# Start-up rescheduling in the fused LM tower kernel: scratch for the weight-remainder test, placement of its squares and reduction, transpose order while the tables are built, and out-projection chunking for the first block

A Trainium2 kernel in raw Bass, reviewed for correctness before it was run.

## The reference

~~~python
import numpy as np
import jax
import jax.numpy as jnp
def _softmax(x, axis=-1):
    return jax.nn.softmax(x, axis=axis)
def _gelu(x):
    return jax.nn.gelu(x, approximate=True)
def _silu(x):
    return jax.nn.silu(x)
def _sigmoid(x):
    return jax.nn.sigmoid(x)
def _layernorm(x, axis=-1, eps=1e-05):
    m = jnp.mean(x, axis=axis, keepdims=True)
    v = jnp.var(x, axis=axis, keepdims=True)
    return (x - m) / jnp.sqrt(v + eps)
def _scatter_add(tgt, idx, src, axis=0):
    return tgt.at[idx].add(src)
def _segment_sum(src, seg, n):
    return jax.ops.segment_sum(src, seg, n)
kernel_name = 'mk_lm_tower_d1_tok_ids2048_r4_62442b'
def setup_inputs(seed: int=0):
    np.random.seed(seed)
    _w = jnp.asarray
    def _rec_inputs():
        import jax
        import jax.numpy as jnp
        _rk = jax.random.key(seed)
        x = jax.random.randint(jax.random.fold_in(_rk, 1), (32, 256), 0, 128, jnp.int32)
        return x
    x = _rec_inputs()
    def _L0_tok_setup():
        import jax, jax.numpy as jnp
        import numpy as np
        VOCAB = 128
        D_VIS = 512
        D_TXT = 512
        EPS = 1e-06
        VOCAB_OFFSET = 0
        def rms_norm(x, weight, eps):
            xf = x.astype(jnp.float32)
            var = jnp.mean(xf * xf, axis=-1, keepdims=True)
            normed = xf * jax.lax.rsqrt(var + eps)
            if weight is not None:
                normed = normed * weight.astype(jnp.float32)
            return normed.astype(x.dtype)
        key = jax.random.key(seed)
        k_ids, k_emb, k_w, k_proj = jax.random.split(key, 4)
        input_ids = jax.random.randint(k_ids, (8, 1024), 0, VOCAB, dtype=jnp.int64)
        emb_table = jax.random.normal(k_emb, (VOCAB, D_VIS), dtype=jnp.float32) * 0.02
        norm_weight = jnp.ones((D_VIS,), dtype=jnp.float32) + 0.01 * jax.random.normal(k_w, (D_VIS,), dtype=jnp.float32)
        proj_weight = jax.random.normal(k_proj, (D_TXT, D_VIS), dtype=jnp.float32) * 0.02
        return {'input_ids': input_ids, 'emb_table': emb_table, 'norm_weight': norm_weight, 'proj_weight': proj_weight}
    _L0_tok_all = _L0_tok_setup()
    _L0_tok_in = {k: v for k, v in _L0_tok_all.items() if k in ('emb_table', 'norm_weight', 'proj_weight')}
    del _L0_tok_all
    def _L0_attn_setup():
        import jax, jax.numpy as jnp
        import numpy as np
        from jax import lax
        B, T, D_MODEL = (4, 512, 512)
        EXPAND, D_CONV = (2, 4)
        D_INNER = D_MODEL * EXPAND
        def _forward(x, w_in, w_out, conv_w, conv_b, D):
            x_proj = jnp.einsum('btc,dc->btd', x, w_in)
            xi, gate = jnp.split(x_proj, 2, axis=-1)
            xc = jnp.transpose(xi, (0, 2, 1))
            xc = lax.conv_general_dilated(xc, conv_w, window_strides=(1,), padding=[(D_CONV - 1, 0)], dimension_numbers=('NCH', 'OIH', 'NCH'), feature_group_count=D_INNER) + conv_b[None, :, None]
            xc = jnp.transpose(xc, (0, 2, 1))
            h = jax.nn.silu(xc) * D[None, None, :] * jax.nn.silu(gate)
            return jnp.einsum('btd,cd->btc', h, w_out)
        key = jax.random.key(seed)
        ks = jax.random.split(key, 5)
        x = jax.random.normal(ks[0], (B, T, D_MODEL), dtype=jnp.float32)
        w_in = jax.random.normal(ks[1], (2 * D_INNER, D_MODEL), dtype=jnp.float32) * D_MODEL ** (-0.5)
        w_out = jax.random.normal(ks[2], (D_MODEL, D_INNER), dtype=jnp.float32) * D_INNER ** (-0.5)
        conv_w = jax.random.normal(ks[3], (D_INNER, 1, D_CONV), dtype=jnp.float32) * D_CONV ** (-0.5)
        conv_b = jax.random.normal(ks[4], (D_INNER,), dtype=jnp.float32) * 0.02
        D = jnp.ones((D_INNER,), dtype=jnp.float32)
        return {'x': x, 'w_in': w_in, 'w_out': w_out, 'conv_w': conv_w, 'conv_b': conv_b, 'D': D}
    _L0_attn_all = _L0_attn_setup()
    _L0_attn_in = {k: v for k, v in _L0_attn_all.items() if k in ('w_in', 'w_out', 'conv_w', 'conv_b', 'D')}
    del _L0_attn_all
    def _L0_ffn_setup():
        import jax, jax.numpy as jnp
        import numpy as np
        D_MODEL = 512
        D_FF = 2048
        BATCH = 4
        SEQ = 512
        MAX_EXP = 4
        NUM_BITS = 8
        C_CHUNKS = 2
        SCALE = 0.1
        def _pow2_ternary(key, out_dim, in_dim, max_exp):
            k1, k2 = jax.random.split(key)
            t = jax.random.randint(k1, (out_dim, in_dim), -1, 2).astype(jnp.float32)
            e = jax.random.randint(k2, (out_dim, in_dim), 0, max_exp + 1).astype(jnp.float32)
            return t * jnp.exp2(-e)
        def _lookup_act(h):
            total_bits = NUM_BITS * C_CHUNKS
            qmax = 2 ** (total_bits - 1) - 1
            qmin = -2 ** (total_bits - 1)
            q = jnp.clip(jnp.round(h / SCALE), qmin, qmax)
            return jax.nn.gelu(q * SCALE)
        key = jax.random.key(seed)
        kx, k1, k2 = jax.random.split(key, 3)
        x = jax.random.normal(kx, (BATCH, SEQ, D_MODEL), dtype=jnp.float32)
        W1 = _pow2_ternary(k1, D_FF, D_MODEL, MAX_EXP)
        W2 = _pow2_ternary(k2, D_MODEL, D_FF, MAX_EXP)
        return {'x': x, 'W1': W1, 'W2': W2}
    _L0_ffn_all = _L0_ffn_setup()
    _L0_ffn_in = {k: v for k, v in _L0_ffn_all.items() if k in ('W1', 'W2')}
    del _L0_ffn_all
    return {'x': x, 'L0_tok_emb_table': _L0_tok_in['emb_table'], 'L0_tok_norm_weight': _L0_tok_in['norm_weight'], 'L0_tok_proj_weight': _L0_tok_in['proj_weight'], 'L0_attn_w_in': _L0_attn_in['w_in'], 'L0_attn_w_out': _L0_attn_in['w_out'], 'L0_attn_conv_w': _L0_attn_in['conv_w'], 'L0_attn_conv_b': _L0_attn_in['conv_b'], 'L0_attn_D': _L0_attn_in['D'], 'L0_ffn_W1': _L0_ffn_in['W1'], 'L0_ffn_W2': _L0_ffn_in['W2']}
def reference(x, L0_tok_emb_table, L0_tok_norm_weight, L0_tok_proj_weight, L0_attn_w_in, L0_attn_w_out, L0_attn_conv_w, L0_attn_conv_b, L0_attn_D, L0_ffn_W1, L0_ffn_W2):
    import jax
    import jax.numpy as jnp
    def _L0_tok_ref(input_ids, emb_table, norm_weight, proj_weight):
        import jax, jax.numpy as jnp
        import numpy as np
        VOCAB = 128
        D_VIS = 512
        D_TXT = 512
        EPS = 1e-06
        VOCAB_OFFSET = 0
        def rms_norm(x, weight, eps):
            xf = x.astype(jnp.float32)
            var = jnp.mean(xf * xf, axis=-1, keepdims=True)
            normed = xf * jax.lax.rsqrt(var + eps)
            if weight is not None:
                normed = normed * weight.astype(jnp.float32)
            return normed.astype(x.dtype)
        hard_emb = emb_table[input_ids - VOCAB_OFFSET]
        hard_emb_norm = rms_norm(hard_emb, norm_weight, EPS)
        proj = jnp.einsum('bsd,ed->bse', hard_emb_norm, proj_weight)
        return rms_norm(proj, None, EPS)
    def _L0_attn_ref(x, w_in, w_out, conv_w, conv_b, D):
        import jax, jax.numpy as jnp
        import numpy as np
        from jax import lax
        B, T, D_MODEL = (4, 512, 512)
        EXPAND, D_CONV = (2, 4)
        D_INNER = D_MODEL * EXPAND
        def _forward(x, w_in, w_out, conv_w, conv_b, D):
            x_proj = jnp.einsum('btc,dc->btd', x, w_in)
            xi, gate = jnp.split(x_proj, 2, axis=-1)
            xc = jnp.transpose(xi, (0, 2, 1))
            xc = lax.conv_general_dilated(xc, conv_w, window_strides=(1,), padding=[(D_CONV - 1, 0)], dimension_numbers=('NCH', 'OIH', 'NCH'), feature_group_count=D_INNER) + conv_b[None, :, None]
            xc = jnp.transpose(xc, (0, 2, 1))
            h = jax.nn.silu(xc) * D[None, None, :] * jax.nn.silu(gate)
            return jnp.einsum('btd,cd->btc', h, w_out)
        return _forward(x, w_in, w_out, conv_w, conv_b, D)
    def _L0_ffn_ref(x, W1, W2):
        import jax, jax.numpy as jnp
        import numpy as np
        D_MODEL = 512
        D_FF = 2048
        BATCH = 4
        SEQ = 512
        MAX_EXP = 4
        NUM_BITS = 8
        C_CHUNKS = 2
        SCALE = 0.1
        def _pow2_ternary(key, out_dim, in_dim, max_exp):
            k1, k2 = jax.random.split(key)
            t = jax.random.randint(k1, (out_dim, in_dim), -1, 2).astype(jnp.float32)
            e = jax.random.randint(k2, (out_dim, in_dim), 0, max_exp + 1).astype(jnp.float32)
            return t * jnp.exp2(-e)
        def _lookup_act(h):
            total_bits = NUM_BITS * C_CHUNKS
            qmax = 2 ** (total_bits - 1) - 1
            qmin = -2 ** (total_bits - 1)
            q = jnp.clip(jnp.round(h / SCALE), qmin, qmax)
            return jax.nn.gelu(q * SCALE)
        h = jnp.einsum('bsd,fd->bsf', x, W1)
        a = _lookup_act(h)
        return jnp.einsum('bsf,df->bsd', a, W2)
    h = _L0_tok_ref(x, L0_tok_emb_table, L0_tok_norm_weight, L0_tok_proj_weight)
    h = h + _L0_attn_ref(_layernorm(h, axis=-1), L0_attn_w_in, L0_attn_w_out, L0_attn_conv_w, L0_attn_conv_b, L0_attn_D)
    h = h + _L0_ffn_ref(_layernorm(h, axis=-1), L0_ffn_W1, L0_ffn_W2)
    return h
_drawn_inputs = setup_inputs
def setup_inputs(seed=0):
    import zlib
    import numpy as np
    out = dict(_drawn_inputs(seed))
    spreads = {'L0_attn_D': (1.0, 0.2)}
    factors = {'L0_tok_norm_weight': 5.09, 'L0_attn_conv_b': 7.399}
    for name, (base, spread) in spreads.items():
        noise = np.random.default_rng([zlib.crc32(name.encode()), seed]).standard_normal(out[name].shape)
        drawn = base * np.exp(spread * noise) if base else spread * noise
        out[name] = jnp.asarray(drawn.astype(out[name].dtype))
    for name, factor in factors.items():
        out[name] = (out[name] * factor).astype(out[name].dtype)
    return out
~~~

## The kernel before

This version passed the check below.

~~~python
import concourse.bass as bass
from concourse import mybir
from contextlib import ExitStack
def lm_tower(nc, x, emb_table, norm_weight, proj_weight, w_in, w_out, conv_w, conv_b, skip_d, w1, w2, out):
    f32, f16 = mybir.dt.float32, mybir.dt.float16
    i16, i32, u32 = mybir.dt.int16, mybir.dt.int32, mybir.dt.uint32
    ALU = mybir.AluOpType
    ACT = mybir.ActivationFunctionType
    AX = mybir.AxisListType
    MAXOP = bass.bass_isa.ReduceOp.max
    P = 128
    SEQS, T = x.shape
    V, DM = emb_table.shape
    DI = w_out.shape[1]
    FF = w1.shape[0]
    TAPS = conv_w.shape[2]
    TOK = SEQS * T
    BT = 512
    NB = TOK // BT
    SB = BT // T
    TT = BT // P
    KD = DM // P
    KI = DI // P
    KF = FF // P
    NP = KF // 2
    last_tap = TAPS - 1
    FFN_UP = KF
    STEPS = FFN_UP + 4 * (TT - 1)
    GATHER_AFTER = [0, 3, 6, 9, 13, 17, 20, 23]
    chunk_at = {i: c for c, i in enumerate(GATHER_AFTER)}
    S_W = 64.0
    S_XI = 64.0
    S_H = 16.0
    S_XN = 256.0
    QUANT = 10.0
    EPS_RMS, EPS_LN = 1e-6, 1e-5
    ids = x.rearrange("s t -> (s t)")
    ids_by_tile = x.rearrange("s (t p) -> (s t) p", p=P)
    out_rows = out.rearrange("s t d -> (s t) d")
    ctx = ExitStack()
    with ctx:
        def sb(name, shape, dt):
            return ctx.enter_context(nc.sbuf_tensor(name, shape, dt))
        def ps(name, shape, dt):
            return ctx.enter_context(nc.psum_tensor(name, shape, dt))
        def sem(name):
            return ctx.enter_context(nc.semaphore(name))
        w1t = sb("w1t", [P, 2, KD, FF], f16)
        w2t = sb("w2t", [P, 2, KF, DM], f16)
        wot = sb("wot", [P, 2, KI, DM], f16)
        xi_tab = sb("xi_tab", [P, 2, DI], f16)
        gate_tab = sb("gate_tab", [P, 2, DI], f16)
        tok_rows = nc.dram_tensor("tok_rows", (V, DM), f32, kind="Internal").ap()
        ids_all = sb("ids_all", [P, TOK // P], u32)
        ids_blk = sb("ids_blk", [P, TT], u32)
        resid = sb("resid", [P, TT, DM], f32)
        ids_bc = sb("ids_bc", [P, BT], i32)
        onehot = sb("onehot", [P, BT], f16)
        z = sb("z", [P, 4, SB, T], f32)
        th = sb("th", [P, 2, BT], f32)
        h_t = sb("h_t", [P, 2, KI, BT], f16)
        h1 = sb("h1", [P, 2 * TT, DM], f32)
        xn = sb("xn", [P, 2, DM], f32)
        xn_t = sb("xn_t", [P, 2, KD, BT], f16)
        quant = sb("quant", [P, 2, 2, BT], i16)
        act32 = sb("act32", [P, 2, 2, BT], f32)
        a_t = sb("a_t", [P, 2, KF, BT], f16)
        out_sb = sb("out_sb", [P, 2, DM], f32)
        ident = sb("ident", [P, P], f32)
        row_id = sb("row_id", [P, 1], i32)
        row_id_f = sb("row_id_f", [P, 1], f32)
        minus_half = sb("minus_half", [P, 1], f32)
        eps_ln = sb("eps_ln", [P, 1], f32)
        cw_raw = sb("cw_raw", [P, KI, TAPS], f32)
        cw = sb("cw", [P, KI, TAPS], f32)
        cb = sb("cb", [P, KI], f32)
        bn = sb("bn", [P, TT, 6], f32)
        mv = sb("mv", [P, TT, 2], f32)
        veps = sb("veps", [P, TT], f32)
        rstd = sb("rstd", [P, TT], f32)
        tab_ss = sb("tab_ss", [P, 3], f32)
        tab_ve = sb("tab_ve", [P, 3], f32)
        tab_rs = sb("tab_rs", [P, 3], f32)
        tab_bn = sb("tab_bn", [P, 6], f32)
        tab_mv = sb("tab_mv", [P, 2], f32)
        low_sq = sb("low_sq", [P, KI], f32)
        low_all = sb("low_all", [P, KI], f32)
        low_max = sb("low_max", [P, 1], f32)
        low_flag = sb("low_flag", [P, 1], i32)
        stage = a_t[:, :, :, :].rearrange("p s k t -> p (s k t)").bitcast(f32).rearrange("p (s u c) -> p s u c", s=4, c=DM)
        embn, tok, tokn = (act32[:, i // 2, i % 2, :] for i in range(3))
        emb, nw_bc = out_sb[:, 0, :], out_sb[:, 1, :]
        d_bc = quant[:, :, :, :].rearrange("p s k t -> p (s k t)").bitcast(f32).rearrange("p (s c) -> p s c", c=DM)
        emb_t = act32[:, 1, 1, :].rearrange("p (k v) -> p k v", k=KD)
        tokn_t = h1[:, 0, :].rearrange("p (k v) -> p k v", k=KD)
        square = h1[:, 1, :]
        ids_raw = h1[0:TOK // P, 2, 0:P].bitcast(i32)
        ids_f = h1[0:TOK // P, 3, 0:P]
        squares = xn_t[:, 0, :, :]
        tmp_h = h_t[:, :, :, :].rearrange("p s k t -> p (s k t)").bitcast(f32).rearrange("p (s c) -> p s c", c=DM)
        proj_t = tmp_h[:, 0:4, :]
        gate_th = tmp_h[:, 4:6, :]
        gate32 = tmp_h[:, 6:8, :]
        win_t = w2t[:, :, :, :].rearrange("p s k c -> p (s k c)").bitcast(f32).rearrange("p (k f) -> p k f", k=KD)
        pf = [ps(f"pf{i}", [P, 2, BT], f32) for i in range(2)]
        px = ps("px", [P, SB, T], f32)
        pg = ps("pg", [P, BT], f32)
        py = [ps(f"py{i}", [P, DM], f32) for i in range(2)]
        quarter = [pf[i // 2][:, i % 2, :] for i in range(4)]
        px_flat = px[:, :, :].rearrange("p s t -> p (s t)")
        tab_bank = [px_flat, pg[:, :], py[0][:, :], py[1][:, :]]
        mix_bank = [py[1], py[0]]
        mix_bank0 = [py[1], py[0]] + [pf[1][:, j, :] for j in range(2)]
        consts_done = sem("consts_done")
        small_in = sem("small_in")
        staged = [sem(f"staged{i}") for i in range(4)]
        unit_ready = sem("unit_ready")
        unit_hi = sem("unit_hi")
        unit_lo = sem("unit_lo")
        tab_a = sem("tab_a")
        tab_v = sem("tab_v")
        tab_g = sem("tab_g")
        tab_p = sem("tab_p")
        gate_hi_done = sem("gate_hi_done")
        gate_lo_done = sem("gate_lo_done")
        low_squared = sem("low_squared")
        low_reduced = sem("low_reduced")
        low_known = sem("low_known")
        ids_loaded = sem("ids_loaded")
        onehot_ready = sem("onehot_ready")
        x_ready = sem("x_ready")
        g_ready = sem("g_ready")
        z_begun = sem("z_begun")
        tap_added = sem("tap_added")
        z_done = sem("z_done")
        tanh_done = sem("tanh_done")
        u_done = sem("u_done")
        h_done = sem("h_done")
        h_hi_done = sem("h_hi_done")
        h_lo_done = sem("h_lo_done")
        ids_staged = sem("ids_staged")
        ids_turned = sem("ids_turned")
        rows_stored = sem("rows_stored")
        gathered = [sem(f"gathered{t}") for t in range(TT)]
        y_ready = sem("y_ready")
        h1_done = sem("h1_done")
        bn_done = sem("bn_done")
        var_done = sem("var_done")
        veps_done = sem("veps_done")
        rstd_done = sem("rstd_done")
        xn_done = sem("xn_done")
        xn_turned = sem("xn_turned")
        xn_hi_done = sem("xn_hi_done")
        xn_lo_done = sem("xn_lo_done")
        f1_ready = sem("f1_ready")
        quant_done = sem("quant_done")
        gelu_done = sem("gelu_done")
        a_lo_done = sem("a_lo_done")
        f2_ready = sem("f2_ready")
        out_done = sem("out_done")
        out_slot_dma = [sem("out_slot_dma0"), sem("out_slot_dma1")]
        block = ctx.enter_context(nc.Block())
        PROJ0, WIN0 = 0, 4
        WOUT0 = WIN0 + 2 * DI // P
        W10 = WOUT0 + TT * (DI // DM)
        W20 = W10 + FF // P
        UNITS = W20 + TT * (FF // DM)
        QUADS = (UNITS - W10) // 4
        LOW_IN_CONV = 6
        def quad_rows(w, i):
            return w[i * 4 * P:(i + 1) * 4 * P, :].rearrange("(u p) c -> p u c", p=P)
        def quad_cols(w, i):
            return w[:, i * DM:(i + 1) * DM].rearrange("(u p) c -> p u c", p=P)
        def ffn_quad(part, c):
            if c < FF // DM:
                return w1t[:, part, :, c * DM:(c + 1) * DM]
            g = c - FF // DM
            return w2t[:, part, 4 * g:4 * g + 4, :]
        def ffn_unit_bank(c, r):
            return tab_bank[r - 2] if c == QUADS - 1 and r >= 2 else quarter[r % 2]
        def ffn_tile(part, c, r):
            return ffn_quad(part, c)[:, :, r * P:(r + 1) * P]
        @block.sync
        def _(sp):
            sp.dma_start(emb, emb_table).then_inc(out_slot_dma[0], 16)
            quads = [quad_rows(proj_weight, 0)]
            quads += [quad_rows(w_in, i) for i in range(2 * DI // DM)]
            quads += [quad_cols(w_out, i) for i in range(DI // DM)]
            quads += [quad_rows(w1, i) for i in range(FF // DM)]
            quads += [quad_cols(w2, i) for i in range(FF // DM)]
            for n, quad in enumerate(quads):
                if n == 7:
                    sp.wait_ge(tab_a, 4)
                    sp.dma_start(tok_rows, tok).then_inc(rows_stored, 16)
                if n >= 4:
                    sp.wait_ge(unit_ready, 4 * (n - 3))
                sp.dma_start(stage[:, n % 4, :, :], quad).then_inc(staged[n % 4], 16)
                if n == 0:
                    sp.dma_start(nw_bc, norm_weight.partition_broadcast(P)).then_inc(out_slot_dma[1], 16)
                    sp.dma_start(ids_raw, ids_by_tile).then_inc(ids_staged, 16)
                if n == 3:
                    sp.dma_start(ids_bc[:, :], ids[0:BT].partition_broadcast(P)).then_inc(ids_loaded, 16)
                    sp.dma_start(d_bc, skip_d.rearrange("(k c) -> k c", k=2).partition_broadcast(P)).then_inc(small_in, 16)
                    sp.dma_start(cw_raw[:, :, :], conv_w.rearrange("(k p) o t -> p k (o t)", p=P)).then_inc(small_in, 16)
                    sp.dma_start(cb[:, :], conv_b.rearrange("(k p) -> p k", p=P), allow_slow_non_contiguous=True).then_inc(small_in, 16)
            sp.wait_ge(onehot_ready, 1)
            sp.dma_start(ids_bc[:, :], ids[BT:2 * BT].partition_broadcast(P)).then_inc(ids_loaded, 16)
            def store(b):
                for t in range(TT):
                    sp.wait_ge(out_done, TT * b + t + 1)
                    sp.dma_start(out_rows[bass.ds(b * BT + t * P, P), :], out_sb[:, t % 2, :]).then_inc(out_slot_dma[t % 2], 16)
            with sp.Fori(0, NB - 2) as b:
                sp.wait_ge(onehot_ready, b + 2)
                sp.dma_start(ids_bc[:, :], ids[bass.ds((b + 2) * BT, BT)].partition_broadcast(P)).then_inc(ids_loaded, 16)
                store(b)
            store(NB - 2)
            store(NB - 1)
            for s in range(2):
                sp.wait_ge(out_slot_dma[s], 16 * (1 + NB * TT // 2))
        @block.gpsimd
        def _(pool):
            nc.gpsimd.memset(ident[:, :], 0.0).then_inc(consts_done, 1)
            nc.gpsimd.memset(minus_half[:, :], -0.5).then_inc(consts_done, 1)
            nc.gpsimd.memset(eps_ln[:, :], EPS_LN).then_inc(consts_done, 1)
            nc.gpsimd.iota(row_id[:, :], pattern=[[0, 1]], base=0, channel_multiplier=1).then_inc(consts_done, 1)
            pool.wait_ge(consts_done, 4)
            nc.gpsimd.affine_select(out=ident[:, :], in_=ident[:, :], compare_op=ALU.not_equal, fill=1.0,
                                    base=0, pattern=[[-1, P]], channel_multiplier=1).then_inc(consts_done, 1)
            def table_rstd(i, src, scale, eps, ready_sem, ready):
                pool.wait_ge(ready_sem, ready)
                nc.gpsimd.tensor_scalar(tab_ve[:, i:i + 1], src, scale, eps, ALU.mult, ALU.add).then_inc(tab_g, 1)
                pool.wait_ge(tab_g, 2 * i + 1)
                nc.gpsimd.tensor_tensor(tab_rs[:, i:i + 1], tab_ve[:, i:i + 1], minus_half[:, :], ALU.pow).then_inc(tab_g, 1)
            table_rstd(0, tab_ss[:, 0:1], 1.0 / DM, EPS_RMS, tab_a, 1)
            table_rstd(1, tab_ss[:, 1:2], 1.0 / DM, EPS_RMS, tab_a, 3)
            table_rstd(2, tab_mv[:, 1:2], 1.0, EPS_LN, tab_v, 4)
            def h_lo(n, c):
                h32 = z[:, c % 4, :, :].rearrange("p s t -> p (s t)")
                pool.wait_ge(h_hi_done, KI * n + c + 1)
                nc.gpsimd.tensor_tensor(h_t[:, 1, c, :], h32, h_t[:, 0, c, :], ALU.subtract).then_inc(h_lo_done, 1)
            def gate_lo(i):
                cols = slice(i * DM, (i + 1) * DM)
                pool.wait_ge(gate_hi_done, i + 1)
                nc.gpsimd.tensor_tensor(gate_tab[:, 1, cols], gate32[:, i, :], gate_tab[:, 0, cols], ALU.subtract).then_inc(gate_lo_done, 1)
            def gather_residual(n, t):
                nc.gpsimd.indirect_dma_start(out=resid[:, t, :], out_offset=None, in_=tok_rows,
                                             in_offset=bass.IndirectOffsetOnAxis(ap=ids_blk[:, t:t + 1], axis=0)).then_inc(gathered[t], 16)
            def layer_rstd(n, t):
                pool.wait_ge(var_done, TT * n + t + 1)
                nc.gpsimd.tensor_tensor(veps[:, t:t + 1], mv[:, t, 1:2], eps_ln[:, :], ALU.add).then_inc(veps_done, 1)
                pool.wait_ge(veps_done, TT * n + t + 1)
                nc.gpsimd.tensor_tensor(rstd[:, t:t + 1], veps[:, t:t + 1], minus_half[:, :], ALU.pow).then_inc(rstd_done, 1)
            pool.wait_ge(rows_stored, 16)
            pool.wait_ge(onehot_ready, 1)
            for t in range(TT):
                gather_residual(0, t)
            gate_lo(0)
            gate_lo(1)
            for c in range(KI):
                h_lo(0, c)
            pool.wait_ge(low_squared, QUADS)
            nc.gpsimd.partition_all_reduce(low_all[:, :], low_sq[:, :], P, MAXOP).then_inc(low_reduced, 1)
            for t in range(TT):
                layer_rstd(0, t)
            with pool.Fori(0, NB - 1) as b:
                n = b + 1
                for c in range(KI):
                    h_lo(n, c)
                    if c == 0:
                        for t in range(TT):
                            gather_residual(n, t)
                for t in range(TT):
                    layer_rstd(n, t)
        @block.scalar
        def _(act):
            def unit_f32(u, dst):
                act.wait_ge(unit_ready, u + 1)
                nc.scalar.activation(dst, quarter[u % 4].rearrange("p (k f) -> p k f", k=KD), ACT.Copy).then_inc(unit_hi, 1)
            def unit_part_hi(u, bank, dst):
                act.wait_ge(unit_ready, u + 1)
                nc.scalar.activation(dst, bank.rearrange("p (k f) -> p k f", k=KD), ACT.Copy, scale=S_W).then_inc(unit_hi, 1)
            act.wait_ge(consts_done, 2)
            nc.scalar.activation(tab_ss[:, 2:3], minus_half[:, :], ACT.Gelu_apprx_tanh)
            act.wait_ge(out_slot_dma[0], 16)
            nc.scalar.activation(square, emb, ACT.Square, accum_out=tab_ss[:, 0:1]).then_inc(tab_a, 1)
            for u in range(4):
                unit_f32(PROJ0 + u, proj_t[:, :, u * P:(u + 1) * P])
            act.wait_ge(tab_p, 1)
            nc.scalar.activation(emb_t, py[1][:, :].rearrange("p (k v) -> p k v", k=KD), ACT.Copy).then_inc(tab_a, 1)
            def win_hi(i):
                for r in range(4):
                    u = 4 * i + r
                    unit_f32(WIN0 + u, win_t[:, :, u * P:(u + 1) * P])
            win_hi(0)
            act.wait_ge(tab_p, 2)
            nc.scalar.activation(square, py[0][:, :], ACT.Square, accum_out=tab_ss[:, 1:2]).then_inc(tab_a, 1)
            act.wait_ge(tab_g, 4)
            nc.scalar.activation(tok, py[0][:, :], ACT.Copy, scale=tab_rs[:, 1:2]).then_inc(tab_a, 1)
            def wout_hi(g):
                for r in range(4):
                    unit_part_hi(WOUT0 + 4 * g + r, quarter[r], wot[:, 0, 4 * g:4 * g + 4, r * P:(r + 1) * P])
            def xi_table_hi(i):
                act.wait_ge(tab_p, 4 + i)
                nc.scalar.activation(xi_tab[:, 0, i * DM:(i + 1) * DM], tab_bank[i], ACT.Copy, scale=S_XI).then_inc(tab_a, 1)
            def gate_table(i):
                act.wait_ge(tab_p, 6 + i)
                nc.scalar.activation(gate_th[:, i, :], py[i][:, :], ACT.Tanh, scale=0.5).then_inc(tab_a, 1)
                nc.scalar.activation(gate32[:, i, :], py[i][:, :], ACT.Copy).then_inc(tab_a, 1)
            def gate_hi(i):
                act.wait_ge(tab_v, 10 + 2 * i)
                nc.scalar.activation(gate_tab[:, 0, i * DM:(i + 1) * DM], gate32[:, i, :], ACT.Copy).then_inc(gate_hi_done, 1)
            win_hi(1)
            act.wait_ge(tab_p, 3)
            nc.scalar.activation(tokn_t, py[1][:, :].rearrange("p (k v) -> p k v", k=KD), ACT.Copy).then_inc(tab_a, 1)
            win_hi(2)
            xi_table_hi(0)
            win_hi(3)
            xi_table_hi(1)
            wout_hi(0)
            gate_table(0)
            wout_hi(1)
            gate_hi(0)
            def begin_conv(n, c):
                act.wait_ge(x_ready, KI * n + c + 1)
                if c >= 4 or not isinstance(n, int):
                    act.wait_ge(h_lo_done, KI * n + c - 3)
                nc.scalar.activation(z[:, c % 4, :, :], px[:, :, :], ACT.Identity,
                                     bias=cb[:, c:c + 1], scale=cw[:, c, last_tap:TAPS]).then_inc(z_begun, 1)
            def tanh(n, c):
                act.wait_ge(z_done, KI * n + c + 1)
                if c >= 2 or not isinstance(n, int):
                    act.wait_ge(u_done, KI * n + c - 1)
                nc.scalar.activation(th[:, c % 2, :], z[:, c % 4, :, :].rearrange("p s t -> p (s t)"),
                                     ACT.Tanh, scale=0.5).then_inc(tanh_done, 1)
            def h_hi(n, c):
                act.wait_ge(h_done, KI * n + c + 1)
                if c == 0 and not isinstance(n, int):
                    act.wait_ge(y_ready, TT * n)
                nc.scalar.activation(h_t[:, 0, c, :], z[:, c % 4, :, :].rearrange("p s t -> p (s t)"), ACT.Copy).then_inc(h_hi_done, 1)
            def xn_hi(n, t):
                act.wait_ge(xn_turned, TT * n + t + 1)
                nc.scalar.activation(xn_t[:, 0, :, t * P:(t + 1) * P], quarter[t % 2].rearrange("p (k v) -> p k v", k=KD),
                                     ACT.Copy, scale=S_XN).then_inc(xn_hi_done, 1)
            def quantise(b, p):
                act.wait_ge(f1_ready, NP * b + p + 1)
                if p >= 2:
                    act.wait_ge(gelu_done, 2 * (NP * b + p) - 2)
                nc.scalar.activation(quant[:, p % 2, :, :], pf[p % 2][:, :, :], ACT.Copy,
                                     scale=QUANT / (S_XN * S_W)).then_inc(quant_done, 1)
            def gelu(b, p):
                act.wait_ge(quant_done, NP * b + p + 1)
                nc.scalar.activation(a_t[:, 0, 2 * p:2 * p + 2, :], quant[:, p % 2, :, :], ACT.Gelu_apprx_tanh,
                                     scale=1.0 / QUANT).then_inc(gelu_done, 1)
                if p >= 2:
                    act.wait_ge(a_lo_done, NP * b + p - 1)
                nc.scalar.activation(act32[:, p % 2, :, :], quant[:, p % 2, :, :], ACT.Gelu_apprx_tanh,
                                     scale=1.0 / QUANT).then_inc(gelu_done, 1)
            begin_conv(0, 0)
            gate_table(1)
            def low_square(c):
                act.wait_ge(unit_lo, W10 - WOUT0 + 4 * (c + 1))
                if c >= 1:
                    act.wait_ge(low_squared, c)
                nc.scalar.activation(squares, ffn_quad(1, c), ACT.Square, accum_out=low_sq[:, c:c + 1]).then_inc(low_squared, 1)
            for c in range(KI):
                for r in range(4):
                    if r == 2:
                        tanh(0, c)
                        if c + 1 < KI:
                            begin_conv(0, c + 1)
                        if c == KI - 1:
                            h_hi(0, c)
                    unit_part_hi(W10 + 4 * c + r, ffn_unit_bank(c, r), ffn_tile(0, c, r))
                if c < KI - 1:
                    h_hi(0, c)
                if c == 0:
                    gate_hi(1)
                if c < LOW_IN_CONV:
                    low_square(c)
            for c in range(LOW_IN_CONV, QUADS):
                low_square(c)
            for t in range(TT):
                xn_hi(0, t)
            with act.Fori(0, NB - 1) as b:
                n = b + 1
                for i in range(STEPS + 1):
                    if i - 2 in chunk_at:
                        tanh(n, chunk_at[i - 2])
                    if i - 4 in chunk_at:
                        h_hi(n, chunk_at[i - 4])
                    if i < FFN_UP and i % 2 == 1:
                        quantise(b, i // 2)
                    if i in chunk_at:
                        begin_conv(n, chunk_at[i])
                    if i < FFN_UP and i % 2 == 1:
                        gelu(b, i // 2)
                for t in range(TT):
                    xn_hi(n, t)
            for p in range(NP):
                quantise(NB - 1, p)
                gelu(NB - 1, p)
        @block.vector
        def _(dve):
            dve.wait_ge(out_slot_dma[0], 16)
            dve.wait_ge(out_slot_dma[1], 16)
            dve.wait_ge(tab_g, 2)
            nc.vector.scalar_tensor_tensor(embn, emb, tab_rs[:, 0:1], nw_bc, ALU.mult, ALU.mult).then_inc(tab_v, 1)
            dve.wait_ge(ids_staged, 16)
            nc.vector.tensor_copy(ids_f, ids_raw).then_inc(ids_turned, 1)
            dve.wait_ge(consts_done, 5)
            nc.vector.tensor_copy(row_id_f[:, :], row_id[:, :]).then_inc(tab_v, 1)
            dve.wait_ge(tab_a, 4)
            nc.vector.bn_stats(tab_bn[:, :], tok).then_inc(tab_v, 1)
            dve.wait_ge(tab_v, 3)
            nc.vector.bn_aggr(tab_mv[:, :], tab_bn[:, :]).then_inc(tab_v, 1)
            dve.wait_ge(tab_g, 6)
            nc.vector.tensor_scalar(tokn, tok, tab_mv[:, 0:1], tab_rs[:, 2:3], ALU.subtract, ALU.mult).then_inc(tab_v, 1)
            dve.wait_ge(ids_turned, 2)
            nc.vector.tensor_copy(ids_all[:, :], px_flat[:, 0:TOK // P]).then_inc(ids_turned, 1)
            dve.wait_ge(small_in, 48)
            nc.vector.tensor_scalar(cw[:, :, :], cw_raw[:, :, :], 1.0 / S_XI, None, ALU.mult).then_inc(tab_v, 1)
            def xi_table_lo(i):
                dve.wait_ge(tab_a, 6 + i)
                nc.vector.scalar_tensor_tensor(xi_tab[:, 1, i * DM:(i + 1) * DM], tab_bank[i], S_XI,
                                               xi_tab[:, 0, i * DM:(i + 1) * DM], ALU.mult, ALU.subtract).then_inc(tab_v, 1)
            def gate_table(i):
                dve.wait_ge(tab_a, 9 + 2 * i)
                nc.vector.scalar_tensor_tensor(gate32[:, i, :], gate_th[:, i, :], 1.0, gate32[:, i, :], ALU.add, ALU.mult).then_inc(tab_v, 1)
                dve.wait_ge(tab_v, 9 + 2 * i)
                nc.vector.scalar_tensor_tensor(gate32[:, i, :], gate32[:, i, :], S_H / 4.0, d_bc[:, i, :], ALU.mult, ALU.mult).then_inc(tab_v, 1)
            def unit_part_lo(u, bank, hi, lo):
                dve.wait_ge(unit_hi, u + 1)
                nc.vector.scalar_tensor_tensor(lo, bank.rearrange("p (k f) -> p k f", k=KD), S_W, hi,
                                               ALU.mult, ALU.subtract).then_inc(unit_lo, 1)
            def wout_lo(g):
                for r in range(4):
                    ks, cols = slice(4 * g, 4 * g + 4), slice(r * P, (r + 1) * P)
                    unit_part_lo(WOUT0 + 4 * g + r, quarter[r], wot[:, 0, ks, cols], wot[:, 1, ks, cols])
            xi_table_lo(0)
            xi_table_lo(1)
            def build_onehot(n):
                nc.vector.tensor_copy(ids_blk[:, :], ids_all[:, bass.ds(TT * n, TT)])
                dve.wait_ge(ids_loaded, 16 * (n + 1))
                nc.vector.tensor_scalar(onehot[:, :], ids_bc[:, :], row_id_f[:, :], None, ALU.is_equal).then_inc(onehot_ready, 1)
            def add_taps(n, c):
                dve.wait_ge(z_begun, KI * n + c + 1)
                zc = z[:, c % 4, :, :]
                for j in range(1, TAPS):
                    if j > 1:
                        dve.wait_ge(tap_added, (TAPS - 2) * (KI * n + c) + j - 1)
                    nc.vector.scalar_tensor_tensor(zc[:, :, j:T], px[:, :, 0:T - j], cw[:, c, last_tap - j:TAPS - j], zc[:, :, j:T],
                                                   ALU.mult, ALU.add).then_inc(tap_added if j < last_tap else z_done, 1)
            def gate(n, c):
                zc = z[:, c % 4, :, :].rearrange("p s t -> p (s t)")
                dve.wait_ge(tanh_done, KI * n + c + 1)
                nc.vector.scalar_tensor_tensor(zc, th[:, c % 2, :], 1.0, zc, ALU.add, ALU.mult).then_inc(u_done, 1)
                dve.wait_ge(u_done, KI * n + c + 1)
                dve.wait_ge(g_ready, KI * n + c + 1)
                nc.vector.tensor_tensor(zc, pg[:, :], zc, ALU.mult).then_inc(h_done, 1)
            def layer_stats(n, slot, t, bank):
                dve.wait_ge(gathered[t], 16 * (n + 1))
                dve.wait_ge(y_ready, TT * n + t + 1)
                row = h1[:, bass.ds(slot + t, 1), :]
                nc.vector.scalar_tensor_tensor(row, bank[:, :].unsqueeze(1), 1.0 / (S_H * S_W), resid[:, t:t + 1, :],
                                               ALU.mult, ALU.add).then_inc(h1_done, 1)
                dve.drain()
                nc.vector.bn_stats(bn[:, t, :], row).then_inc(bn_done, 1)
                dve.drain()
                nc.vector.bn_aggr(mv[:, t, :], bn[:, t, :]).then_inc(var_done, 1)
            def layer_norm(n, slot, t):
                dve.wait_ge(rstd_done, TT * n + t + 1)
                if t >= 2 or not isinstance(n, int):
                    dve.wait_ge(xn_turned, TT * n + t - 1)
                nc.vector.tensor_scalar(xn[:, t % 2:t % 2 + 1, :], h1[:, bass.ds(slot + t, 1), :], mv[:, t, 0:1], rstd[:, t:t + 1],
                                        ALU.subtract, ALU.mult).then_inc(xn_done, 1)
            def xn_lo(n, t):
                dve.wait_ge(xn_hi_done, TT * n + t + 1)
                tile = slice(t * P, (t + 1) * P)
                nc.vector.scalar_tensor_tensor(xn_t[:, 1, :, tile], quarter[t % 2].rearrange("p (k v) -> p k v", k=KD), S_XN,
                                               xn_t[:, 0, :, tile], ALU.mult, ALU.subtract).then_inc(xn_lo_done, 1)
            def act_lo(b, p):
                dve.wait_ge(gelu_done, 2 * (NP * b + p) + 2)
                nc.vector.tensor_tensor(a_t[:, 1, 2 * p:2 * p + 2, :], act32[:, p % 2, :, :], a_t[:, 0, 2 * p:2 * p + 2, :],
                                        ALU.subtract).then_inc(a_lo_done, 1)
            def finish(b, slot, t):
                dve.wait_ge(f2_ready, TT * b + t + 1)
                dve.wait_ge(out_slot_dma[t % 2], 16 * (1 + TT // 2 * b + t // 2))
                nc.vector.scalar_tensor_tensor(out_sb[:, t % 2:t % 2 + 1, :], py[t % 2][:, :].unsqueeze(1), 1.0 / S_W,
                                               h1[:, bass.ds(slot + t, 1), :], ALU.mult, ALU.add).then_inc(out_done, 1)
            build_onehot(0)
            wout_lo(0)
            gate_table(0)
            wout_lo(1)
            add_taps(0, 0)
            gate_table(1)
            for c in range(KI):
                for r in range(4):
                    if r == 2:
                        gate(0, c)
                    unit_part_lo(W10 + 4 * c + r, ffn_unit_bank(c, r), ffn_tile(0, c, r), ffn_tile(1, c, r))
                if c + 1 < KI:
                    add_taps(0, c + 1)
            for t in range(TT + 2):
                if t < TT:
                    layer_stats(0, 0, t, mix_bank0[t])
                if 1 <= t <= TT:
                    layer_norm(0, 0, t - 1)
                if t == 2:
                    dve.wait_ge(low_reduced, 1)
                    nc.vector.tensor_reduce(low_max[:, :], low_all[:, :], AX.X, ALU.max).then_inc(low_known, 1)
                if t == 3:
                    dve.wait_ge(low_known, 1)
                    nc.vector.tensor_scalar(low_flag[:, :], low_max[:, :], 0.0, None, ALU.is_gt).then_inc(low_known, 1)
                if t >= 2:
                    xn_lo(0, t - 2)
            with dve.Fori(0, NB - 1) as b:
                n = b + 1
                slot = dve.snap((b % 2) * TT)
                slot_n = dve.snap((n % 2) * TT)
                build_onehot(n)
                for i in range(STEPS):
                    if i - 3 in chunk_at:
                        gate(n, chunk_at[i - 3])
                    if 3 <= i <= FFN_UP + 1 and i % 2 == 1:
                        act_lo(b, i // 2 - 1)
                    if i > FFN_UP and i % 4 == 1 and i // 4 > FFN_UP // 4:
                        finish(b, slot, (i - FFN_UP) // 4 - 1)
                    if i in chunk_at:
                        add_taps(n, chunk_at[i])
                finish(b, slot, TT - 2)
                for t in range(TT):
                    layer_stats(n, slot_n, t, mix_bank[t % 2])
                    layer_norm(n, slot_n, t)
                    if t >= 1:
                        xn_lo(n, t - 1)
                xn_lo(n, TT - 1)
                finish(b, slot, 3)
            for p in range(NP):
                act_lo(NB - 1, p)
            for t in range(TT):
                finish(NB - 1, (NB - 1) % 2 * TT, t)
        @block.tensor
        def _(pe):
            def turn(dst, src):
                for k in range(4):
                    mm = nc.tensor.transpose(dst[:, k * P:(k + 1) * P], src[:, k * P:(k + 1) * P], ident[:, :])
                return mm
            pe.wait_ge(consts_done, 5)
            pe.wait_ge(staged[0], 16)
            for u in range(4):
                turn(quarter[u], stage[:, 0, u, :]).then_inc(unit_ready, 1)
            pe.wait_ge(tab_v, 1)
            turn(py[1][:, :], embn).then_inc(tab_p, 1)
            def turn_quad(quad):
                pe.wait_ge(staged[quad % 4], 16 * (quad // 4 + 1))
                for r in range(4):
                    turn_unit(4 * quad + r)
            def turn_unit(u):
                if u - 4 < WOUT0:
                    pe.wait_ge(unit_hi, u - 3)
                else:
                    pe.wait_ge(unit_lo, u - 3 - WOUT0)
                turn(quarter[u % 4], stage[:, u // 4 % 4, u % 4, :]).then_inc(unit_ready, 1)
            def turn_ffn_unit(c, r):
                quad = W10 // 4 + c
                if r == 0:
                    pe.wait_ge(staged[quad % 4], 16 * (quad // 4 + 1))
                if c == QUADS - 1 and r == 2:
                    pe.wait_ge(z_done, KI)
                elif c == QUADS - 1 and r == 3:
                    pe.wait_ge(h_done, KI)
                else:
                    pe.wait_ge(unit_lo, W10 - WOUT0 + 4 * c + r - 1)
                turn(ffn_unit_bank(c, r), stage[:, quad % 4, r, :]).then_inc(unit_ready, 1)
            def table(i):
                if i == 0:
                    pe.wait_ge(tab_a, 5)
                if i == 0:
                    pe.wait_ge(ids_turned, 3)
                pe.wait_ge(unit_hi, WIN0 + 4 * (i + 1))
                for k in range(KD):
                    mm = nc.tensor.matmul(tab_bank[i], tokn_t[:, k, :], win_t[:, k, i * DM:(i + 1) * DM], start=(k == 0), stop=(k == KD - 1))
                mm.then_inc(tab_p, 1)
            turn_quad(1)
            pe.wait_ge(tab_a, 2)
            for k in range(KD):
                mm = nc.tensor.matmul(py[0][:, :], emb_t[:, k, :], proj_t[:, k, :], start=(k == 0), stop=(k == KD - 1))
            mm.then_inc(tab_p, 1)
            pe.wait_ge(ids_turned, 1)
            nc.tensor.transpose(px_flat[:, 0:TOK // P], ids_f, ident[0:TOK // P, 0:TOK // P]).then_inc(ids_turned, 1)
            turn_quad(2)
            pe.wait_ge(tab_v, 5)
            turn(py[1][:, :], tokn).then_inc(tab_p, 1)
            turn_quad(3)
            table(0)
            turn_quad(4)
            table(1)
            turn_quad(5)
            table(2)
            turn_quad(6)
            def gather_x(n, c):
                if c == 0:
                    pe.wait_ge(onehot_ready, n + 1)
                    if isinstance(n, int):
                        pe.wait_ge(tab_v, 8)
                else:
                    pe.wait_ge(z_done, KI * n + c)
                for s in range(2):
                    mm = nc.tensor.matmul(px_flat, xi_tab[:, s, c * P:(c + 1) * P], onehot[:, :], start=(s == 0), stop=(s == 1))
                mm.then_inc(x_ready, 1)
            def gather_gate(n, c):
                if c >= 1:
                    pe.wait_ge(h_done, KI * n + c)
                if c % 4 == 0 and isinstance(n, int):
                    pe.wait_ge(gate_lo_done, c // 4 + 1)
                for s in range(2):
                    mm = nc.tensor.matmul(pg[:, :], gate_tab[:, s, c * P:(c + 1) * P], onehot[:, :], start=(s == 0), stop=(s == 1))
                mm.then_inc(g_ready, 1)
            def mix(bank, t, k):
                for s, w in ((0, 0), (0, 1), (1, 0)):
                    mm = nc.tensor.matmul(bank[:, :], h_t[:, s, k, t * P:(t + 1) * P], wot[:, w, k, :],
                                          start=(k == 0 and s == w), stop=(k == KI - 1 and s == 1))
                return mm
            def mix_tile(b, t):
                n = b + 1
                if t == 0:
                    pe.wait_ge(h_lo_done, KI * (n + 1))
                if t >= 2:
                    pe.wait_ge(h1_done, TT * n + t - 1)
                else:
                    pe.wait_ge(out_done, TT * b + t + 2)
                for k in range(KI):
                    mm = mix(mix_bank[t % 2], t, k)
                mm.then_inc(y_ready, 1)
            def turn_xn(n, t):
                pe.wait_ge(xn_done, TT * n + t + 1)
                if t >= 2:
                    pe.wait_ge(xn_lo_done, TT * n + t - 1)
                turn(quarter[t % 2], xn[:, t % 2, :]).then_inc(xn_turned, 1)
            def ffn_up(b, f, low):
                p, j = f // 2, f % 2
                if f == 0:
                    pe.wait_ge(xn_lo_done, TT * (b + 1))
                if p >= 2 and j == 0:
                    pe.wait_ge(quant_done, NP * b + p - 1)
                parts = ((0, 0), (0, 1), (1, 0)) if low else ((0, 0), (0, 1))
                cols = slice(f * P, (f + 1) * P)
                for k in range(KD):
                    for w, s in parts:
                        mm = nc.tensor.matmul(pf[p % 2][:, j, :], w1t[:, w, k, cols], xn_t[:, s, k, :],
                                              start=(k == 0 and w == s), stop=(k == KD - 1 and (w, s) == parts[-1]))
                if j == 1:
                    mm.then_inc(f1_ready, 1)
            def ffn_down(b, t, low, k0=0, k1=KF):
                tile = slice(t * P, (t + 1) * P)
                parts = ((0, 0), (1, 0), (0, 1)) if low else ((0, 0), (1, 0))
                for k in range(k0, k1):
                    if t == 0 and k % 2 == 0:
                        pe.wait_ge(a_lo_done, NP * b + k // 2 + 1)
                    for s, w in parts:
                        mm = nc.tensor.matmul(py[t % 2][:, :], a_t[:, s, k, tile], w2t[:, w, k, :],
                                              start=(k == 0 and s == w), stop=(k == KF - 1 and (s, w) == parts[-1]))
                if k1 == KF:
                    mm.then_inc(f2_ready, 1)
            gather_x(0, 0)
            table(3)
            def mix_chunk(k, tiles):
                pe.wait_ge(h_lo_done, k + 1)
                for t in tiles:
                    mm = mix(mix_bank0[t], t, k)
                    if k == KI - 1:
                        mm.then_inc(y_ready, 1)
            for c in range(KI):
                turn_ffn_unit(c, 0)
                turn_ffn_unit(c, 1)
                if c == 0:
                    gather_gate(0, 0)
                if c == 1:
                    pe.wait_ge(unit_lo, W10 - WOUT0)
                if c >= 2:
                    mix_chunk(c - 2, range(TT // 2, TT))
                if c + 1 < KI:
                    gather_x(0, c + 1)
                if c < KI - 1:
                    turn_ffn_unit(c, 2)
                    turn_ffn_unit(c, 3)
                    gather_gate(0, c + 1)
                if c >= 1:
                    mix_chunk(c - 1, range(TT // 2))
            turn_ffn_unit(KI - 1, 2)
            mix_chunk(KI - 2, range(TT // 2, TT))
            turn_ffn_unit(KI - 1, 3)
            mix_chunk(KI - 1, range(TT))
            pe.wait_ge(unit_lo, UNITS - WOUT0)
            for t in range(TT):
                turn_xn(0, t)
            pe.wait_ge(low_known, 2)
            def blocks(low):
                with pe.Fori(0, NB - 1) as b:
                    n = b + 1
                    for i in range(STEPS):
                        if i < FFN_UP:
                            ffn_up(b, i, low)
                        else:
                            t, part = divmod(i - FFN_UP, 4)
                            if t == 2 and part == 0:
                                pe.wait_ge(out_done, TT * b + 1)
                            ffn_down(b, t, low, part * KF // 4, (part + 1) * KF // 4)
                        if i in chunk_at:
                            gather_x(n, chunk_at[i])
                        if i - 1 in chunk_at:
                            gather_gate(n, chunk_at[i - 1])
                    mix_tile(b, 0)
                    mix_tile(b, 1)
                    turn_xn(n, 0)
                    mix_tile(b, 2)
                    turn_xn(n, 1)
                    mix_tile(b, 3)
                    pe.wait_ge(h1_done, TT * n + 3)
                    ffn_down(b, 3, low, 0, KF // 4)
                    turn_xn(n, 2)
                    ffn_down(b, 3, low, KF // 4, 3 * KF // 4)
                    turn_xn(n, 3)
                    ffn_down(b, 3, low, 3 * KF // 4, KF)
                last = NB - 1
                for f in range(KF):
                    ffn_up(last, f, low)
                for t in range(TT):
                    pe.wait_ge(out_done, TT * last + max(t - 1, 0))
                    ffn_down(last, t, low)
            any_low = pe.value_load(low_flag[0:1, 0:1], min_val=0, max_val=1)
            with pe.If(any_low):
                blocks(True)
            with pe.Else():
                blocks(False)
_INS = ['x', 'L0_tok_emb_table', 'L0_tok_norm_weight', 'L0_tok_proj_weight', 'L0_attn_w_in', 'L0_attn_w_out',
        'L0_attn_conv_w', 'L0_attn_conv_b', 'L0_attn_D', 'L0_ffn_W1', 'L0_ffn_W2']
_OUTS = [((32, 256, 512), 'float32')]
def kernel(**inputs):
    import numpy as _np
    import concourse.bacc as _bacc
    from concourse import mybir as _mybir
    from concourse.bass_utils import run_bass_kernel_spmd as _run
    nc = _bacc.Bacc("TRN2", target_bir_lowering=False, num_devices=1)
    arrays, args = {}, []
    for name in _INS:
        a = _np.ascontiguousarray(inputs[name])
        arrays[f"in_{name}_dram"] = a
        args.append(nc.dram_tensor(f"in_{name}_dram", a.shape, _mybir.dt.from_np(a.dtype), kind="ExternalInput").ap())
    for i, (shape, dtype) in enumerate(_OUTS):
        dt = _mybir.dt.from_np(_np.dtype(dtype))
        args.append(nc.dram_tensor(f"out_{i}_dram", shape, dt, kind="ExternalOutput").ap())
    lm_tower(nc, *args)
    r = _run(nc, [arrays], core_ids=[0])
    return r.results[0]["out_0_dram"]
~~~

## The change

The change shortens the prologue. The throw-away output of the squares that test for low weight parts moves from `xn_t` to the idle `act32`, so the first layer norm no longer has to wait for that test. ScalarE computes squares 0..5 one chunk later, at a point where their input should already be there, and the Pool reduction and its two VectorE follow-ups slide behind the first two row tiles. TensorE turns the fourth weight quad before it needs the normalised token table, and block 0's output projection handles all four row tiles of a chunk together.

~~~diff
--- before.py
+++ after.py
@@ -95,9 +95,9 @@
         tokn_t = h1[:, 0, :].rearrange("p (k v) -> p k v", k=KD)
         square = h1[:, 1, :]
         ids_raw = h1[0:TOK // P, 2, 0:P].bitcast(i32)
         ids_f = h1[0:TOK // P, 3, 0:P]
-        squares = xn_t[:, 0, :, :]
+        squares = act32[:, :, :, :].rearrange("p s k t -> p (s k) t")
         tmp_h = h_t[:, :, :, :].rearrange("p s k t -> p (s k t)").bitcast(f32).rearrange("p (s c) -> p s c", c=DM)
         proj_t = tmp_h[:, 0:4, :]
         gate_th = tmp_h[:, 4:6, :]
         gate32 = tmp_h[:, 6:8, :]
@@ -257,12 +257,13 @@
             gate_lo(0)
             gate_lo(1)
             for c in range(KI):
                 h_lo(0, c)
-            pool.wait_ge(low_squared, QUADS)
-            nc.gpsimd.partition_all_reduce(low_all[:, :], low_sq[:, :], P, MAXOP).then_inc(low_reduced, 1)
             for t in range(TT):
                 layer_rstd(0, t)
+                if t == 1:
+                    pool.wait_ge(low_squared, QUADS)
+                    nc.gpsimd.partition_all_reduce(low_all[:, :], low_sq[:, :], P, MAXOP).then_inc(low_reduced, 1)
             with pool.Fori(0, NB - 1) as b:
                 n = b + 1
                 for c in range(KI):
                     h_lo(n, c)
@@ -364,8 +365,10 @@
                 nc.scalar.activation(squares, ffn_quad(1, c), ACT.Square, accum_out=low_sq[:, c:c + 1]).then_inc(low_squared, 1)
             for c in range(KI):
                 for r in range(4):
                     if r == 2:
+                        if 1 <= c <= LOW_IN_CONV:
+                            low_square(c - 1)
                         tanh(0, c)
                         if c + 1 < KI:
                             begin_conv(0, c + 1)
                         if c == KI - 1:
@@ -374,10 +377,8 @@
                 if c < KI - 1:
                     h_hi(0, c)
                 if c == 0:
                     gate_hi(1)
-                if c < LOW_IN_CONV:
-                    low_square(c)
             for c in range(LOW_IN_CONV, QUADS):
                 low_square(c)
             for t in range(TT):
                 xn_hi(0, t)
@@ -504,12 +505,12 @@
                 if t < TT:
                     layer_stats(0, 0, t, mix_bank0[t])
                 if 1 <= t <= TT:
                     layer_norm(0, 0, t - 1)
-                if t == 2:
+                if t == 3:
                     dve.wait_ge(low_reduced, 1)
                     nc.vector.tensor_reduce(low_max[:, :], low_all[:, :], AX.X, ALU.max).then_inc(low_known, 1)
-                if t == 3:
+                if t == 4:
                     dve.wait_ge(low_known, 1)
                     nc.vector.tensor_scalar(low_flag[:, :], low_max[:, :], 0.0, None, ALU.is_gt).then_inc(low_known, 1)
                 if t >= 2:
                     xn_lo(0, t - 2)
@@ -588,11 +589,11 @@
             mm.then_inc(tab_p, 1)
             pe.wait_ge(ids_turned, 1)
             nc.tensor.transpose(px_flat[:, 0:TOK // P], ids_f, ident[0:TOK // P, 0:TOK // P]).then_inc(ids_turned, 1)
             turn_quad(2)
+            turn_quad(3)
             pe.wait_ge(tab_v, 5)
             turn(py[1][:, :], tokn).then_inc(tab_p, 1)
-            turn_quad(3)
             table(0)
             turn_quad(4)
             table(1)
             turn_quad(5)
@@ -663,35 +664,33 @@
                 if k1 == KF:
                     mm.then_inc(f2_ready, 1)
             gather_x(0, 0)
             table(3)
-            def mix_chunk(k, tiles):
+            def mix_chunk(k):
                 pe.wait_ge(h_lo_done, k + 1)
-                for t in tiles:
+                for t in range(TT):
                     mm = mix(mix_bank0[t], t, k)
                     if k == KI - 1:
                         mm.then_inc(y_ready, 1)
             for c in range(KI):
                 turn_ffn_unit(c, 0)
                 turn_ffn_unit(c, 1)
                 if c == 0:
                     gather_gate(0, 0)
-                if c == 1:
+                if c == 2:
                     pe.wait_ge(unit_lo, W10 - WOUT0)
                 if c >= 2:
-                    mix_chunk(c - 2, range(TT // 2, TT))
+                    mix_chunk(c - 2)
                 if c + 1 < KI:
                     gather_x(0, c + 1)
                 if c < KI - 1:
                     turn_ffn_unit(c, 2)
                     turn_ffn_unit(c, 3)
                     gather_gate(0, c + 1)
-                if c >= 1:
-                    mix_chunk(c - 1, range(TT // 2))
+            mix_chunk(KI - 2)
             turn_ffn_unit(KI - 1, 2)
-            mix_chunk(KI - 2, range(TT // 2, TT))
             turn_ffn_unit(KI - 1, 3)
-            mix_chunk(KI - 1, range(TT))
+            mix_chunk(KI - 1)
             pe.wait_ge(unit_lo, UNITS - WOUT0)
             for t in range(TT):
                 turn_xn(0, t)
             pe.wait_ge(low_known, 2)
~~~

## The check

The check is the build for the chip, then a run in the instruction-level simulator with its race detector on. The run must end, and the outputs must be finite and agree with the reference within bounds. The ways it can end:

A. it passes
B. a data race: two accesses to the same memory (SBUF, PSUM or DRAM) that nothing orders, a PSUM bank conflict among them
C. a semaphore race: a wait that different increments can meet, or an increment or clear that is not ordered with a wait and can change what the wait sees
D. deadlock or hang: instructions wait on each other for ever, whether the build finds the cycle, the simulator stops, or the run times out
E. NaN or inf turns up in an output or on the way
F. wrong values: finite, but they differ from the reference by more than the check allows
G. a read of memory that was never written or still holds another tile's data, or an access out of bounds
H. the build refuses the kernel: no space, an operand or instruction that the hardware rules do not allow, or a check of the builder such as low-precision accumulation
I. the chip stops the program with an error

## The review, before the run

Constants: TT=4, KD=4, KI=8, KF=16, WOUT0=20, W10=28, UNITS=60, QUADS=8.

**New home of `squares` (least trusted).** `act32` also holds `embn`, `tok`, `tokn` and `emb_t`. The first overwrite is `low_square(0)` on ScalarE at c=1, r=2.
- `embn`, `emb_t` and `tokn` are read by TensorE under `tab_p` 1, 2 and 3. ScalarE has waited for all three.
- VectorE's reads of `tok` come before every `unit_lo` increment, and `low_square(0)` waits for `unit_lo` 12.
- The store `sp.dma_start(tok_rows, tok)` also reads `tok`, and ScalarE never waits for `rows_stored`. The chain is indirect. Pool waits `rows_stored` before `gate_lo(0)`. `gather_gate(0, 0)` waits `gate_lo_done` 1, VectorE's `gate(0, 0)` waits `g_ready` 1, and ScalarE's `h_hi(0, 0)` waits `h_done` 1 at the end of c=0. That is before c=1, so the store is ordered.
- Successive squares are ordered by `act.wait_ge(low_squared, c)`.
- The first `gelu` write follows `low_square(7)` through `low_squared` 8, `low_reduced`, `low_known` 2, `f1_ready` and `quantise`.

The shape is [128, 4, 512], matching `ffn_quad`. Only `low_sq` is read afterwards.

**`xn_t`.** Pool's old early wait also protected `xn_hi` against the squares. With the squares gone from `xn_t`, layer-norm tiles 0 and 1 may precede that wait.

**Counts of squares.** c=1..6 gives `low_square(0..5)`, and the tail loop gives 6 and 7. That is eight increments against Pool's wait for 8. Each column of `low_sq` is written once.

**ScalarE cycle check.** At chunk c, `low_square(c-1)` needs `unit_lo` 8+4c, which is VectorE finishing quad c-1. That needs `tanh(0, c-1)` and high units (c-1, 2) and (c-1, 3), all issued earlier on ScalarE. It also needs `gather_gate(0, c-1)` and turns issued earlier on TensorE. There is no cycle.

**Reduction order.** Pool does rstd 0 and 1, the reduction, then rstd 2 and 3. VectorE first needs rstd 2 at t=3 in `layer_norm`, and waits `low_reduced` just after it. `low_square(6)` and `(7)` depend on `unit_lo` 36 and 40, complete before VectorE's layer loop, and on `low_squared` 6 and 7 from the earlier squares. `xn_lo(0, 0)` at t=2 needs `xn_hi`, which follows the squares on ScalarE and does not need Pool's reduction. `t == 4` lies inside `range(TT + 2)`, so `low_known` reaches 2.

**`turn_quad(3)` moved up.** Units 12–15 wait `unit_hi` 9–12, from `win_hi(1)`, which stands before ScalarE's wait for `tab_p` 3. `win_hi(1)` needs `tab_p` 2, `tab_g` 4 and `unit_ready` 9–12, all independent of the moved transpose. `py[1]` was emptied by `tab_a` 2, already waited. `quarter` reuse keeps its `unit_hi` guard. `staged[3]` comes from the fourth load, which has no wait.

**Mix chunks.** c=2..7 issues chunks 0..5, then 6 and 7 follow: each once, in order, with `start` at k=0 and `stop` at k=7. `y_ready` rises four times in tile order.
- Tiles 2 and 3 accumulate in `pf[1]`. FFN turns use only the two banks of `pf[0]`, then `px` and `pg`, so no open group is touched.
- The last `wout` reads of `pf[1]` and the writes of `wot` are covered by `unit_lo` 8 before chunk 0.
- The `py` reads by `gate_table` are covered: VectorE waits `tab_a` 11 before the `unit_lo` increments that TensorE observes.
- `h_t` has eight slots, so later consumption blocks no producer. `h_hi` of block 1 waits `y_ready`.

**Last turns.** Turn (7,2) into `px` waits `z_done` 8. Turn (7,3) into `pg` waits `h_done` 8. Chunk 6 now precedes both and needs only `h_lo_done` 7, from ScalarE's c=6, which those turns do not feed.

**Lost transitive waits.** TensorE's later `gather_x`, `gather_gate` and turns each carry their own waits, so delaying mix removes no ordering. The same holds for ScalarE's `unit_part_hi`, `begin_conv` and `h_hi`.

**Numerics.** The products are the same and each bank's accumulation order over k is unchanged. The squares' stored copy is now fp32 and is discarded. `W1` and `W2` are signed powers of two or zero, so the low parts are zero and the flag stays 0.

Chances: A 93, B 3, C 0.5, D 1.5, E 0.5, F 0.5, G 0.5, H 0.5, I 0.

Forecast: A

## The result

The version passed the check.

## An earlier try

An earlier version of this change failed with a data race:

~~~text
RaceCondition: Single-core race (core 0)
WRITE(xn_t) without proper synchronization with prior op WRITE(xn_t) which is Activation instruction #106, but this WRITE is only synchronized with Activation instructions through #105.
Prior Instruction I-547 : ACT Activation wait:S[low_squared]>=7 out=[dt.float16@xn_t_set:[[4096, 128], [1, 2048]], dt.float32@low_sq_set+7:[[8, 128], [1, 1]]] in=[dt.float16@w2t_set+14336:[[16384, 128], [1, 2048]], 0, 1, 0] func=ActivationFunctionType.Square  update:S[low_squared]++1
Current Instruction I-549 : ACT Activation wait:S[xn_turned]>=1 out=[dt.float16@xn_t_set:[[4096, 128], [512, 4], [1, 128]]] in=[dt.float32@pf0_set:[[1024, 128], [1, 512]], 0, 256, 0] func=ActivationFunctionType.Copy  update:S[xn_hi_done]++1
~~~

From that version to this one:

~~~diff
--- before.py
+++ after.py
@@ -96,7 +96,7 @@
         square = h1[:, 1, :]
         ids_raw = h1[0:TOK // P, 2, 0:P].bitcast(i32)
         ids_f = h1[0:TOK // P, 3, 0:P]
-        squares = xn_t[:, 0, :, :]
+        squares = act32[:, :, :, :].rearrange("p s k t -> p (s k) t")
         tmp_h = h_t[:, :, :, :].rearrange("p s k t -> p (s k t)").bitcast(f32).rearrange("p (s c) -> p s c", c=DM)
         proj_t = tmp_h[:, 0:4, :]
         gate_th = tmp_h[:, 4:6, :]
~~~

## Which parts matter

Each of these was run through the same check:

- the change without its part at lines 99 to 99 (from `squares = xn_t[:, 0, :, :]`) of the kernel before: failed with a data race ("RaceCondition: Single-core race (core 0) / WRITE(xn_t) without proper synchronization with prior op WRITE(xn_t) which is Activation instruction #106, but this WRITE is only synchronized with Activation instructions through #105. / Prior Instruction I-547 : ACT Activation wait:S[low_squared]>=7 out=[dt.float16@xn_t_set:[[4096, 128], [1, 2048]], dt.float32@low_sq_set+7:[[8, 128], [1, 1]]] in=[dt.float16@w2t_set+14336:[[16384, 128], [1, 2048]], 0, 1, 0] func=ActivationFunctionType.Square  update:S[low_squared]++1")
- the change without its part at lines 261 to 368 (from `pool.wait_ge(low_squared, QUADS)`) of the kernel before: deadlocked ("DeadlockException: Deadlock detected! / simulate(): machine quiescent with 35 timeline(s) still parked — deadlock: /   core 0 I-1019: parked on SemWait { wait: SyncWait { sync_type: semaphore, id: 142, ant_name: Some("rstd_done"), wait_mode: sem_ge_imm, wait_value: Some(1), wait_reg: None }, receive_overhead_ns: 7 }")
- the change without its part at lines 378 to 379 (from `if c < LOW_IN_CONV:`) of the kernel before: failed with a data race ("RaceCondition: Single-core race (core 0) / WRITE(act32) without proper synchronization with prior op WRITE(act32) which is Activation instruction #51, but this WRITE is only synchronized with Activation instructions through #48. / Prior Instruction I-420 : ACT Activation wait:S[unit_lo]>=12 out=[dt.float32@act32_set:[[2048, 128], [1, 2048]], dt.float32@low_sq_set:[[8, 128], [1, 1]]] in=[dt.float16@w1t_set+8192:[[16384, 128], [2048, 4], [1, 512]], 0, 1, 0] func=ActivationFunctionType.Square  update:S[low_squared]++1")

## Why

**Home of the squares.** This decides it. In the kernel before, `squares` lay in `xn_t`. What kept `xn_hi(0, 0)` off the last square was a Pool wait elsewhere: `pool.wait_ge(low_squared, QUADS)` stood before `layer_rstd(0, 0)`. So `rstd_done` 1, then `xn_done` 1, then `xn_turned` 1 all implied `low_squared` 8.

The change moves that wait behind `layer_rstd(0, 1)`, and `xn_turned` 1 no longer implies it. The earlier try kept `xn_t` and failed; the run without the new `squares` line gave the same message. I-547 waits `low_squared` 7 and writes `low_sq_set+7`, so it is `low_square(7)`. I-549 waits `xn_turned` 1, so it is `xn_hi(0, 0)`. Both run on ScalarE, and program order there did not count as synchronisation.

With `act32` the next writer is the second activation of `gelu(0, 0)`. It is ordered by `low_squared` 8, `low_reduced`, `low_known` 2 (`pe.wait_ge(low_known, 2)`), `f1_ready` 1 and `quant_done` 1. No single line shows this chain. A second chain gives the same order: Pool's wait for `low_squared` 8 stands before `layer_rstd(0, 2)`, so `rstd_done` 3, `xn_done` 3 and `xn_turned` 3 imply it, and ScalarE waits for `xn_turned` 3 in `xn_hi(0, 2)` before any `gelu`.

**Earlier contents of `act32`.** The DRAM store of `tok` is the last reader that is hard to see. `low_square(0)` waits `unit_lo` 12. VectorE reaches that count after `gate(0, 0)`, which waits `g_ready` 1. That needs `gate_lo_done` 1, and Pool issues `gate_lo(0)` after `pool.wait_ge(rows_stored, 16)`.

**Number of squares.** The new call gives c = 0..5 and the tail gives 6 and 7: eight, as Pool waits for.
- The run that kept the old `if c < LOW_IN_CONV:` call issues squares 0..5 twice. It raced on `act32`, with I-420 as prior; its `unit_lo` 12 and `low_sq_set` at offset 0 make it `low_square(0)`. The current instruction is not printed. The second `low_square(0)` fits: `if c >= 1` gives it no `low_squared` wait.
- The run without lines 261 to 368 restores Pool's early wait and drops the new call, while the old call stays deleted. In code order ScalarE reaches `low_square(6)` before any `xn_hi`. Pool reaches `pool.wait_ge(low_squared, QUADS)` before `layer_rstd(0, 0)`. VectorE reaches `layer_norm(0, 0, 0)` at t = 1. No square 0..5 exists, so ScalarE waits for `low_squared` 6 at value 0, Pool waits for 8, and VectorE waits for `rstd_done` 1, the wait the tool printed. This tests the count, not Pool's placement alone.

**`turn_quad(3)` moved up.** Units 12..15 wait `unit_hi` 9..12. `win_hi(1)` gives these, before ScalarE waits `tab_p` 3. `turn_quad(4)` in the same place would need `unit_hi` 13..16 from `win_hi(2)`, which stands after that wait: a cycle (not run).

**Mix chunks.** Tiles 2 and 3 accumulate in `pf[1]`. `ffn_unit_bank` gives only the two banks of `pf[0]`, then `px` and `pg`, so no turn enters an open group. Chunks 0..7 are issued once each, in order.

**Not settled.** `W1` and `W2` are built as zero or signed powers of two. If `jnp.exp2` yields these exactly, the low parts are zero and the flag stays 0, and `blocks(True)` is not exercised with these weights. No run shown prints the flag. The TensorE reordering was not run with its parts left out, and nothing shows how much time the change saves.

## On a chip

The pass says nothing of a run on silicon. The Trainium skill's PSUM page says a bank collision there raises an error and can corrupt data; here the semaphore chains read from the code keep TensorE's turns and mixes apart from the evacuations of the same bank. No run on a chip is shown, nor one in which the low weight parts are known to be nonzero.

## The review in hindsight

The forecast was right. The deciding step was to list every earlier user of `act32` and the first later writer. It followed the `tok` store to ScalarE through `rows_stored`, `gate_lo_done`, `g_ready` and `h_done`, and the squares to `gelu` through `low_known` and `f1_ready`.

It also saw that "Pool's old early wait also protected `xn_hi` against the squares". That is the ordering whose loss broke the earlier try, and it shows that the new `squares` line and the moved Pool wait belong together.

The count of eight squares was checked too, and the two runs with a wrong number of squares show that this count mattered. The review did not say that zero weight parts would leave the `blocks(True)` path untested; it used the zero only to close the numerics.

## What to carry to other kernels

When a wait is moved later, list every pair of accesses it ordered by transitivity, scratch writes whose values nobody reads included. The race here was between two writes on one engine, and program order did not count. When scratch moves to another buffer, trace both ends: the last reader of the old contents, DMA stores included, and the first later writer. When an incrementing call is moved, count the total again: one copy too many raced and a missing one deadlocked.
